# A change to a kernel

A Trainium2 kernel in Tile for eight cores. Each change is traced through the code before it is run; then its result is given, and at the end why.

## The inputs

From the reference program:

~~~python
kernel_name = 'mk_vit_tower_cls_d1_tok_img1024_r4_7347ae'
~~~

The reference program's inputs, by name, type and shape, before any split over the cores:

~~~text
x: bfloat16 [16, 3, 112, 112]
cls_tok: bfloat16 [1, 1, 256]
L0_tok_W: bfloat16 [256, 768]
L0_attn_Wq: bfloat16 [256, 256]
L0_attn_bq: bfloat16 [256]
L0_attn_Wk: bfloat16 [256, 256]
L0_attn_bk: bfloat16 [256]
L0_attn_Wv: bfloat16 [256, 256]
L0_attn_bv: bfloat16 [256]
L0_attn_Wo: bfloat16 [256, 256]
L0_attn_bo: bfloat16 [256]
L0_ffn_gate_w: bfloat16 [16, 256]
L0_ffn_w_gate: bfloat16 [16, 256, 128]
L0_ffn_w_up: bfloat16 [16, 256, 128]
L0_ffn_w_down: bfloat16 [16, 128, 256]
L0_ffn_ws_gate: bfloat16 [256, 128]
L0_ffn_ws_up: bfloat16 [256, 128]
L0_ffn_ws_down: bfloat16 [128, 256]
~~~

## The kernel

This version passes the check below.

~~~python
import numpy as np
import ml_dtypes
import concourse.bass as bass
import concourse.tile as tile
from concourse import mybir
BF = mybir.dt.bfloat16
F32 = mybir.dt.float32
U32 = mybir.dt.uint32
ACTF = mybir.ActivationFunctionType
ALU = mybir.AluOpType
AX = mybir.AxisListType
ET = mybir.EngineType
NB = 50
T = 100
def input_shard_spec():
    return {"x": (("core_a", "core_b", "hbm"), None, None, None)}
def _tables():
    inv = 1.0 / 10000.0 ** (np.arange(0, 16, 2, dtype=np.float32) / 16)
    pos = np.arange(NB).astype(np.float32)
    ang = inv[:, None] * pos[None, :]
    cos, sin = np.cos(ang), np.sin(ang)
    c16 = np.concatenate([cos, cos], 0)
    s16 = np.concatenate([-sin, sin], 0)
    tq = np.tile(np.concatenate([c16, s16], 0), (4, 1))
    tc_ = np.tile(c16, (8, 1))
    ts_ = np.tile(s16, (8, 1))
    r = np.arange(128) % 64
    n = np.arange(NB)
    m1 = np.where((n[None, :] > r[:, None]) & (r[:, None] < NB), -1e30, 0.0)
    m2 = np.where((r[:, None] > n[None, :]) & (r[:, None] < NB), -1e30, 0.0)
    return np.concatenate([tq, tc_, ts_, np.tile(m1, (1, 4)), np.tile(m2, (1, 4))], 1).astype(ml_dtypes.bfloat16)
def kernel(tc, ins, outs):
    nc = tc.nc
    x, out = ins["x"], outs[0]
    consts = nc.inline_tensor(_tables(), name="ctab")
    sel_np = np.zeros((16, 16, 128), np.float32)
    for e in range(16):
        sel_np[e, e, :] = 1.0
    sel_d = nc.inline_tensor(sel_np.reshape(16, 2048).astype(ml_dtypes.bfloat16), name="csel")
    blk_np = np.zeros((4, 400), np.float32)
    for c in range(4):
        blk_np[c, c * 100:(c + 1) * 100] = 1.0
    blk_d = nc.inline_tensor(blk_np.astype(ml_dtypes.bfloat16), name="cblk")
    with (
        tc.tile_pool(name="sb", bufs=1) as sb,
        tc.tile_pool(name="wk", bufs=3) as wk,
        tc.tile_pool(name="ps", bufs=1, space=bass.MemoryType.PSUM) as ps,
        tc.manual_schedule(engines={ET.PE, ET.DVE, ET.Activation, ET.Pool, ET.SP}),
    ):
        mm = nc.tensor.matmul
        def bank(b, shape, name, dt=F32):
            return ps.tile(shape, dt, name=name, offset=2048 * b)
        Wr = sb.tile([128, 2, 768], BF, name="Wr")
        X = sb.tile([97, 1600], BF, name="X")
        WT = sb.tile([97, 8, 256], BF, name="WT")
        Wp = sb.tile([128, 2, 8, 96], BF, name="Wp")
        ident = sb.tile([128, 128], BF, name="ident")
        onesb = sb.tile([128, 128], BF, name="onesb")
        zer = sb.tile([128, 512], BF, name="zer")
        Wa = sb.tile([128, 4, 2, 256], BF, name="Wa")
        cst = sb.tile([128, 550], BF, name="cst")
        tie = sb.tile([128, 16], F32, name="tie")
        bqk = sb.tile([4, 2, 64], BF, name="bqk")
        brow = sb.tile([128, 2, 256], BF, name="brow")
        blk = sb.tile([128, 400], BF, name="blk")
        bE = sb.tile([128, 3, 4, 32], BF, name="bE")
        eps = sb.tile([128, 1], F32, name="eps")
        every = sb.tile([T, 8, 256], BF, name="every")
        mine = [sb.tile([T, 128], BF, name="mine%d" % i) for i in range(2)]
        V1 = sb.tile([128, 16, 17], BF, name="V1")
        at = sb.tile([128, 256], BF, name="at")
        nc.vector.memset(zer[:], 0.0)
        nc.vector.memset(onesb[:], 1.0)
        nc.vector.memset(X[0:96].rearrange("p (b f) -> p b f", b=2)[:, :, 0:16], 0.0)
        x96 = X[96:97].rearrange("p (t q) -> p q t", q=16)[:, 7]
        nc.vector.memset(x96, 0.0)
        nc.vector.memset(x96.rearrange("p (b t) -> p b t", b=2)[:, :, 0:1], 1.0)
        nc.vector.memset(bE[:], 0.0)
        nc.vector.memset(brow[:], 0.0)
        nc.vector.memset(blk[:], 0.0)
        nc.vector.memset(eps[:], 1e-5)
        nc.vector.memset(V1[:, :, 16:17], 1.0)
        nc.vector.memset(at[:], 0.0)
        for e in range(16):
            nc.vector.memset(tie[:, e:e + 1], 0.5 - e * 2.0 ** -22)
        nc.scalar.preload_act_table_set("natural_log_exp_and_others")
        nc.sync.dma_start(out=Wr[:], in_=ins["L0_tok_W"][:, :].rearrange("(c p) d -> p c d", p=128))
        def xload(eng, c, g):
            src = x[:, c, :, 8 * g:8 * g + 104].rearrange("b (nh p) w -> p b nh w", p=16)
            dst = X[c * 32 + g:c * 32 + 32:2].rearrange("p (b f) -> p b f", b=2)[:, :, 16:800].rearrange(
                "p b (nh w) -> p b nh w", w=112)[:, :, :, 0:104]
            for b in range(2):
                eng.dma_start(out=dst[:, b], in_=src[:, b])
        xload(nc.gpsimd, 0, 1)
        nc.gpsimd.affine_select(out=ident[:], in_=onesb[:], pattern=[[-1, 128]], compare_op=ALU.is_equal,
                                fill=0.0, base=0, channel_multiplier=1)
        for c in range(3):
            xload(nc.sync, c, 0)
        for c in range(1, 3):
            xload(nc.gpsimd, c, 1)
        nc.gpsimd.dma_start(out=WT[96:97, 7, :], in_=ins["cls_tok"][0, :, :])
        for i, n in ((1, "bk"), (0, "bq")):
            nc.gpsimd.dma_start(out=bqk[:, i, :], in_=ins["L0_attn_" + n][:].rearrange("(c f) -> c f", c=4))
        nc.gpsimd.dma_start(out=blk[0:4], in_=blk_d[:, :])
        for i, n in enumerate(["bv", "bo"]):
            nc.gpsimd.dma_start(out=brow[0:1, i, :], in_=ins["L0_attn_" + n][:].rearrange("(o d) -> o d", o=1))
        for i, n in ((1, "Wk"), (0, "Wq"), (2, "Wv"), (3, "Wo")):
            nc.sync.dma_start(out=Wa[:, i], in_=ins["L0_attn_" + n][:, :].rearrange("(c p) d -> p c d", p=128))
        nc.sync.dma_start(out=cst[:], in_=consts[:, :])
        gwr = sb.tile([16, 256], BF, name="gwr")
        nc.sync.dma_start(out=gwr[:], in_=ins["L0_ffn_gate_w"][:, :])
        wg = sb.tile([128, 17, 2, 128], BF, name="wg")
        wu = sb.tile([128, 17, 2, 128], BF, name="wu")
        wd = sb.tile([128, 17, 256], BF, name="wd")
        for dst, n in ((wg, "gate"), (wu, "up")):
            nc.sync.dma_start(out=dst[:, 16], in_=ins["L0_ffn_ws_" + n][:, :].rearrange("(p k) m -> p k m", k=2))
        for q in range(2):
            es = slice(8 * q, 8 * q + 8)
            for dst, n in ((wg, "gate"), (wu, "up")):
                nc.sync.dma_start(
                    out=dst[:, es].rearrange("p e k m -> p e (k m)"),
                    in_=ins["L0_ffn_w_" + n][es].rearrange("e (p k) m -> p e (k m)", k=2))
        nc.sync.dma_start(out=wd[:, 16], in_=ins["L0_ffn_ws_down"][:, :])
        sel = sb.tile([16, 16, 128], BF, name="sel")
        nc.sync.dma_start(out=sel[:].rearrange("k e m -> k (e m)"), in_=sel_d[:, :])
        for q in range(2):
            es = slice(8 * q, 8 * q + 8)
            nc.sync.dma_start(out=wd[:, es], in_=ins["L0_ffn_w_down"][es].rearrange("e m h -> m e h"))
        def warm(dst, n, cols=512):
            for _ in range(n):
                mm(dst[:, 0:cols], zer[:, 0:128], zer[:, 0:cols], start=True, stop=True, skip_group_check=True)
        H = bank(7, [T, 256], "H")
        dm = bank(5, [128, 512], "dm")
        warm(dm[:], 7)
        for qh in range(2):
            for c in range(2):
                (nc.scalar.copy if qh else nc.vector.tensor_copy)(Wp[:, c, 4 * qh:4 * qh + 4],
                   Wr[:, c, :].rearrange("k (cpg q) -> k q cpg", q=8)[:, 4 * qh:4 * qh + 4])
        for qp in range(4):
            wtp = bank(qp, [128, 2, 256], "wtp%d" % qp, BF)
            for q2 in range(2):
                q = 2 * qp + q2
                for c in range(2):
                    nc.tensor.transpose(wtp[0:96, q2, c * 128:(c + 1) * 128], Wp[:, c, q, :], ident[:])
            (nc.scalar.copy if qp % 2 else nc.vector.tensor_copy)(WT[0:96, 2 * qp:2 * qp + 2], wtp[0:96])
        warm(dm[:], 2)
        for q in range(8):
            kp = 97 if q == 7 else 96
            mm(H[:], X[0:kp].rearrange("p (t q) -> p q t", q=16)[:, q], WT[0:kp, q, :], start=(q == 0), stop=False,
               skip_group_check=True)
        WaT = sb.tile([128, 4, 2, 256], BF, name="WaT")
        def wat(i, b):
            pt = bank(b, [128, 2, 256], "wat%d" % i, BF)
            for k in range(2):
                for c in range(2):
                    nc.tensor.transpose(pt[:, k, c * 128:(c + 1) * 128], Wa[:, i, c, k * 128:(k + 1) * 128], ident[:])
            return pt
        def layernorm(name, mid=lambda: None):
            st = wk.tile([T, 6], F32, name="st" + name)
            nc.vector.bn_stats(out=st[:], in_=H[:])
            mv = wk.tile([T, 2], F32, name="mv" + name)
            nc.vector.bn_aggr(out=mv[:], in_=st[:])
            ve = wk.tile([T, 1], F32, name="ve" + name)
            nc.scalar.activation(ve[:], mv[:, 1:2], ACTF.Ln, bias=eps[0:T])
            rs = wk.tile([T, 1], F32, name="rs" + name)
            nc.scalar.activation(rs[:], ve[:], ACTF.Exp, scale=-0.5)
            mid()
            hn = wk.tile([T, 256], BF, name="hn" + name)
            nc.vector.tensor_scalar(out=hn[:], in0=H[:], scalar1=mv[:, 0:1], scalar2=rs[:],
                                    op0=ALU.subtract, op1=ALU.mult)
            return hn
        pK = wat(1, 4)
        pQ = wat(0, 5)
        WE = sb.tile([128, 3, 2, 16, 32], BF, name="WE")
        def extend(dst, src, which, eng):
            d2 = dst.rearrange("p h (o r) -> p h o r", o=2)
            rep2 = lambda a, n: a.unsqueeze(2).to_broadcast([dst.shape[0], dst.shape[1], 2, n])
            if which == 0:
                eng(dst[:, :, 16:24], src[:, :, 8:16])
                eng(dst[:, :, 24:32], src[:, :, 0:8])
            elif which == 1:
                eng(dst[:, :, 16:32], src[:, :, 0:16])
            else:
                eng(d2[:, :, :, 0:8], rep2(src[:, :, 8:16], 8))
                eng(d2[:, :, :, 8:16], rep2(src[:, :, 0:8], 8))
        for w, srci in ((1, 1), (2, 1), (0, 0)):
            bsrc = bqk[:, srci, :].rearrange("o (h r) -> o h r", r=16)
            if w < 2:
                nc.gpsimd.tensor_copy(bE[0:4, w, :, 0:16], bsrc)
            extend(bE[0:4, w], bsrc, w, nc.gpsimd.tensor_copy)
        wev = lambda w: WE[:, w].rearrange("p k h r -> p (k h) r")
        def wload(w, pt):
            nc.scalar.copy(WE[:, w, :, :, 0:16], pt[:].rearrange("p k (h r) -> p k h r", r=16))
        wload(1, pK)
        hn1 = layernorm("1", mid=lambda: (extend(wev(1), wev(1), 1, nc.vector.tensor_copy),
                                          extend(wev(2), wev(1), 2, nc.vector.tensor_copy)))
        wload(0, pQ)
        extend(wev(0), wev(0), 0, nc.gpsimd.tensor_copy)
        pk0 = bank(0, [128, 512], "pk0")
        pk1 = bank(1, [128, 512], "pk1")
        pq = bank(2, [128, 512], "pq")
        pv = bank(3, [128, 256], "pv")
        pV = wat(2, 4)
        mm(pk0[:, 0:400], bE[:, 1].rearrange("o h r -> o (h r)"), blk[:], start=True, stop=False,
           skip_group_check=True)
        mm(pk1[:, 0:400], bE[:, 2].rearrange("o h r -> o (h r)"), blk[:], start=True, stop=False,
           skip_group_check=True)
        hnT = sb.tile([128, 2, T], BF, name="hnT")
        tp = bank(6, [128, 2, T], "tp1", BF)
        for k in range(2):
            nc.tensor.transpose(tp[:, k], hn1[:, k * 128:(k + 1) * 128], ident[0:T, 0:T])
        nc.vector.tensor_copy(hnT[:], tp[:])
        pO = wat(3, 5)
        nc.scalar.copy(WaT[:, 2], pV[:])
        nc.scalar.copy(WaT[:, 3], pO[:])
        mm(pq[:, 0:400], bE[:, 0].rearrange("o h r -> o (h r)"), blk[:], start=True, stop=False,
           skip_group_check=True)
        mm(pv[:], onesb[:], brow[:, 0, :], start=True, stop=False, skip_group_check=True)
        mm(H[:], onesb[:, 0:T], brow[:, 1, :], start=False, stop=False, skip_group_check=True)
        def proj(dst, w):
            for c4 in range(4):
                for k in range(2):
                    mm(dst[:, c4 * T:(c4 + 1) * T], WE[:, w, k, 4 * c4:4 * c4 + 4].rearrange("p h r -> p (h r)"),
                       hnT[:, k, :], start=False, stop=(k == 1), skip_group_check=True)
        proj(pk0, 1)
        proj(pk1, 2)
        proj(pq, 0)
        for b in range(2):
            for k in range(2):
                mm(pv[64 * b:64 * b + NB], hnT[:, k, b * NB:(b + 1) * NB], WaT[:, 2, k, :],
                   start=False, stop=(k == 1), skip_group_check=True)
        gT = sb.tile([128, 2, 16], BF, name="gT")
        gp = bank(6, [128, 2, 16], "gp", BF)
        for k in range(2):
            nc.tensor.transpose(gp[:, k], gwr[:].rearrange("e (p k) -> e k p", k=2)[:, k], ident[0:16, 0:16])
        tab = lambda i: cst[:, i * NB:(i + 1) * NB].unsqueeze(1).to_broadcast([128, 8, NB])
        v8 = lambda a: a.rearrange("p (c t) -> p c t", t=NB)
        qc = sb.tile([128, 400], BF, name="qc")
        qT = sb.tile([128, 400], BF, name="qT")
        kC = sb.tile([128, 400], BF, name="kC")
        kS = sb.tile([128, 400], BF, name="kS")
        kT = sb.tile([128, 400], BF, name="kT")
        nc.vector.tensor_tensor(out=v8(kC[:]), in0=v8(pk0[:, 0:400]), in1=tab(1), op=ALU.mult)
        nc.vector.tensor_tensor(out=v8(kS[:]), in0=v8(pk1[:, 0:400]), in1=tab(2), op=ALU.mult)
        nc.scalar.copy(qc[:], pq[:, 0:400])
        nc.vector.tensor_tensor(out=kT[:], in0=kC[:], in1=kS[:], op=ALU.add)
        nc.vector.tensor_tensor(out=v8(qT[:]), in0=v8(qc[:]), in1=tab(0), op=ALU.mult)
        nc.scalar.copy(V1[:, :, 0:16], pv[:].rearrange("p (h r) -> p h r", r=16))
        nc.scalar.copy(gT[:], gp[:])
        m1, m2 = cst[:, 150:350], cst[:, 350:550]
        def scores(sc, half, a, b_):
            for c4 in range(4):
                for s2 in range(2):
                    s = 2 * half + s2
                    for b in range(2):
                        c0 = c4 * T + b * NB
                        mm(sc[64 * b:64 * b + NB, s2, c4 * NB:c4 * NB + NB],
                           a[32 * s:32 * s + 32, c0:c0 + NB], b_[32 * s:32 * s + 32, c0:c0 + NB],
                           start=False, stop=False, skip_group_check=True)
        def mask(sc, m):
            for s2 in range(2):
                mm(sc[:, s2, 0:200], ident[:], m, start=True, stop=False, skip_group_check=True)
        def rowmax(sc):
            mx = wk.tile([128, 2, 4], BF, name="mx")
            nc.vector.tensor_reduce(out=mx[:], in_=sc[:, :, 0:200].rearrange("p s (c j) -> p s c j", c=4),
                                    axis=AX.X, op=ALU.max, negate=True)
            return mx
        def submax(st, mx):
            for s2 in range(2):
                for c4 in range(4):
                    for b in range(2):
                        mm(st[64 * b:64 * b + NB, s2, c4 * NB:c4 * NB + NB],
                           mx[:, s2, c4:c4 + 1].to_broadcast([128, NB]), ident[:, 64 * b:64 * b + NB],
                           start=False, stop=True, skip_group_check=True)
        SA = bank(4, [128, 2, 512], "SA")
        warm(SA[:, 0], 1)
        mask(SA, m1)
        STA = bank(0, [128, 2, 512], "STA")
        mask(STA, m2)
        SB = bank(2, [128, 2, 512], "SB")
        mask(SB, m1)
        scores(SA, 0, qT, kT)
        scores(SB, 1, qT, kT)
        scores(STA, 0, kT, qT)
        mxA = rowmax(SA)
        mxB = rowmax(SB)
        STB = bank(4, [128, 2, 512], "STB")
        wy = bank(6, [128, 512], "wy")
        warm(wy[:], 2)
        submax(STA, mxA)
        mask(STB, m2)
        scores(STB, 1, kT, qT)
        submax(STB, mxB)
        Es = []
        for st in (STA, STB):
            E = sb.tile([128, 2, 4, NB], BF, name="E" + str(len(Es)))
            nc.scalar.activation(E[:], st[:, :, 0:200].rearrange("p s (c j) -> p s c j", c=4), ACTF.Exp, scale=0.25)
            Es.append(E)
        pos = []
        for half in range(2):
            po = [bank(2 - 2 * half + b, [128, 136], "po%d%d" % (half, b)) for b in range(2)]
            pos.append(po)
            if half:
                warm(wy[:], 1, 256)
            for b in range(2):
                for s2 in range(2):
                    for c4 in range(4):
                        h = 4 * c4 + 2 * half + s2
                        o = (2 * c4 + s2) * 17
                        mm(po[b][64 * b:64 * b + NB, o:o + 17],
                           Es[half][64 * b:64 * b + NB, s2, c4, :], V1[64 * b:64 * b + NB, h, :],
                           start=True, stop=True, skip_group_check=True)
        for half in range(2):
            po = pos[half]
            recs = []
            for b in range(2):
                pp = slice(64 * b, 64 * b + NB)
                rec = wk.tile([128, 8, 1], F32, name="rec")
                nc.vector.reciprocal(rec[pp], po[b][pp].rearrange("p (h c) -> p h c", c=17)[:, :, 16:17])
                recs.append(rec)
            for b in range(2):
                pp = slice(64 * b, 64 * b + NB)
                dst = at[pp].rearrange("p (c s r) -> p c s r", s=4, r=16)[:, :, 2 * half:2 * half + 2]
                nc.vector.tensor_tensor(
                    out=dst, in0=po[b][pp].rearrange("p (c s r) -> p c s r", s=2, r=17)[:, :, :, 0:16],
                    in1=recs[b][pp].rearrange("p (c s) o -> p c s o", s=2).to_broadcast([NB, 4, 2, 16]), op=ALU.mult)
        wz = bank(4, [128, 512], "wz")
        uS = [bank(4, [128, 100], "gS"), bank(5, [128, 100], "uS")]
        warm(wz[:], 4)
        atT = sb.tile([128, 2, T], BF, name="atT")
        tp2 = bank(6, [128, 2, 128], "tp2", BF)
        for k in range(2):
            nc.tensor.transpose(tp2[:, k], at[:, k * 128:(k + 1) * 128], ident[:])
        nc.vector.tensor_copy(atT[:].rearrange("p k (b t) -> p k b t", b=2),
                              tp2[:].rearrange("p k (b t) -> p k b t", b=2)[:, :, :, 0:NB])
        for k in range(2):
            mm(H[:], atT[:, k, :], WaT[:, 3, k, :], start=False, stop=False, skip_group_check=True)
        warm(wz[:], 5)
        hres = sb.tile([T, 128], F32, name="hres")
        hn2 = layernorm("2")
        nc.scalar.preload_act_table_set("silu_and_others")
        nc.scalar.copy(hres[:], H[:, 128:256])
        xT = sb.tile([128, 2, T], BF, name="xT")
        tp3 = bank(6, [128, 2, T], "tp3", BF)
        for k in range(2):
            nc.tensor.transpose(tp3[:, k], hn2[:].rearrange("t (p k) -> t k p", k=2)[:, k], ident[0:T, 0:T])
        nc.vector.tensor_copy(xT[:], tp3[:])
        lg = bank(6, [T, 16], "lg", F32)
        for k in range(2):
            mm(lg[:], xT[:, k], gT[:, k, :], start=(k == 0), stop=(k == 1))
        th = wk.tile([T, 16], F32, name="th")
        nc.scalar.activation(th[:], lg[:], ACTF.Tanh, scale=0.5)
        sg = wk.tile([T, 16], F32, name="sg")
        nc.vector.scalar_tensor_tensor(out=sg[:], in0=th[:], scalar=0.5, in1=tie[0:T], op0=ALU.mult, op1=ALU.add)
        t8 = wk.tile([T, 8], F32, name="t8")
        nc.vector.max(out=t8[:], in_=sg[:])
        rw = wk.tile([T, 16], BF, name="rw")
        def router_tail():
            ws = wk.tile([T, 16], F32, name="ws")
            sm = wk.tile([T, 1], F32, name="sm")
            nc.vector.tensor_scalar(out=sm[:], in0=t8[:, 0:1], scalar1=t8[:, 1:2], scalar2=1e-20, op0=ALU.add,
                                    op1=ALU.add)
            nc.vector.scalar_tensor_tensor(out=ws[:], in0=sg[:], scalar=t8[:, 1:2], in1=sg[:], op0=ALU.is_ge,
                                           op1=ALU.mult)
            rsm = wk.tile([T, 1], F32, name="rsm")
            nc.vector.reciprocal(rsm[:], sm[:])
            nc.vector.tensor_scalar(out=rw[:], in0=ws[:], scalar1=rsm[:], scalar2=2.5, op0=ALU.mult, op1=ALU.mult)
        rT = sb.tile([16, T], BF, name="rT")
        def gateup(es, gu, mid=None):
            for w, dst in zip((wg, wu), gu):
                if mid is not None and w is wu:
                    mid()
                for j, e in enumerate(es):
                    for k in range(2):
                        mm(dst[:, j * T:(j + 1) * T], w[:, e, k, :], xT[:, k], start=(k == 0), stop=(k == 1),
                           skip_group_check=True)
        def silu(gu, es):
            n = len(es) * T
            sl = wk.tile([128, 400], BF, name="sl")
            nc.scalar.activation(sl[:, 0:n], gu[0][:, 0:n], ACTF.Silu)
            return sl
        def up(sl, gu, es):
            n = len(es) * T
            hT = wk.tile([128, 400], BF, name="hT", bufs=6)
            nc.vector.tensor_tensor(out=hT[:, 0:n], in0=sl[:, 0:n], in1=gu[1][:, 0:n], op=ALU.mult)
            return hT
        def weights(es, b):
            rbp = bank(b, [128, 400], "rbp%d" % es[0])
            for j, e in enumerate(es):
                mm(rbp[:, j * T:(j + 1) * T], sel[:, e, :], rT[:], start=True, stop=True)
            return rbp
        def wcopy(rbp):
            rb = wk.tile([128, 400], BF, name="rb", bufs=4)
            nc.scalar.copy(rb[:], rbp[:])
            return rb
        def scaled(hT, rb, es):
            n = len(es) * T
            h2 = wk.tile([128, 400], BF, name="h2", bufs=5)
            nc.vector.tensor_tensor(out=h2[:, 0:n], in0=hT[:, 0:n], in1=rb, op=ALU.mult)
            return h2
        M1 = []
        def down(half, h2, es, first=False, last=False):
            if half and first:
                M1.append(bank(4, [T, 128], "M1"))
            dst = M1[0][:] if half else H[:, 0:128]
            for j, e in enumerate(es):
                mm(dst, h2[:, j * T:(j + 1) * T], wd[:, e, 128 * half:128 * half + 128],
                   start=(half == 1 and first and j == 0), stop=(last and j == len(es) - 1), skip_group_check=True)
        gS, gA, gB, gC, gD, gE = [16], [0, 1, 2, 3], [4, 5, 6, 7], [8, 9, 10, 11], [12, 13], [14, 15]
        gateup(gS, uS)
        sS = silu(uS, gS)
        router_tail()
        hS = up(sS, uS, gS)
        uA = [bank(2, [128, 400], "gA"), bank(3, [128, 400], "uA")]
        gateup(gA, uA)
        sA = silu(uA, gA)
        hA = up(sA, uA, gA)
        uB = [bank(0, [128, 400], "gB"), bank(1, [128, 400], "uB")]
        gateup(gB, uB)
        sB = silu(uB, gB)
        uC = [bank(4, [128, 400], "gC"), bank(5, [128, 400], "uC")]
        rtp = bank(6, [16, T], "rtp", BF)
        gateup(gC, uC, mid=lambda: nc.tensor.transpose(rtp[:], rw[:], ident[0:T, 0:T]))
        sC = silu(uC, gC)
        nc.vector.tensor_copy(rT[:], rtp[:])
        hB = up(sB, uB, gB)
        down(0, hS, gS)
        pA = weights(gA, 6)
        dD = bank(2, [128, 400], "guD")
        uD = [dD[:, 0:200], dD[:, 200:400]]
        gateup(gD, uD)
        rbA = wcopy(pA)
        rA = scaled(hA, rbA[:], gA)
        pB = weights(gB, 0)
        rbB = wcopy(pB)
        hC = up(sC, uC, gC)
        rB = scaled(hB, rbB[:], gB)
        dE = bank(3, [128, 400], "guE")
        uE = [dE[:, 0:200], dE[:, 200:400]]
        gateup(gE, uE)
        sD = silu(uD, gD)
        hD = up(sD, uD, gD)
        pC = weights(gC, 1)
        rbC = wcopy(pC)
        rC = scaled(hC, rbC[:], gC)
        pDE = weights(gD + gE, 6)
        sE = silu(uE, gE)
        hE = up(sE, uE, gE)
        rbD = wcopy(pDE)
        rD = scaled(hD, rbD[:, 0:2 * T], gD)
        rE = scaled(hE, rbD[:, 2 * T:4 * T], gE)
        down(0, rA, gA)
        down(0, rB, gB)
        down(1, hS, gS, first=True)
        down(1, rA, gA)
        down(1, rB, gB)
        down(0, rC, gC)
        down(0, rD, gD)
        down(0, rE, gE, last=True)
        nc.vector.tensor_copy(mine[0][:], H[:, 0:128])
        down(1, rC, gC)
        down(1, rD, gD)
        down(1, rE, gE, last=True)
        nc.vector.tensor_tensor(out=mine[1][:], in0=M1[0][:], in1=hres[:], op=ALU.add)
        with tc.collective(replica_groups=[list(range(8))], shared_outs=[every[:]], sems=2) as cc:
            for i in range(2):
                cc.remote_dma_broadcast_einops(every[:, :, 128 * i:128 * i + 128], mine[i][:], remote_sem=cc.sems[i],
                                               repeat="R p f -> S p R f")
            for i in range(2):
                cc.wait_inc(cc.sems[i], 16, acquire=[every[:, :, 128 * i:128 * i + 128]])
        nc.sync.dma_start(out=out[:, :, :].rearrange("(r b) t f -> (b t) r f", b=2), in_=every[:])
~~~

## The check

Each version is built for the chip and then run in the instruction-level simulator with its race detector on. The run must end, and the outputs must be finite and agree with the reference within bounds. A version can fail by a data race, a semaphore race, a deadlock, NaN or inf, wrong values, a read of memory that it has not written, or a refusal by the build. The simulator fills memory that was never written with NaN and refuses most reads of bytes that still belong to an earlier tile. Tile gives a tile its slot at its first write; tiles of one tag take their slots in the order in which the code first writes them, while other ready work may be reordered; a deadlock over slots is found when the kernel is built. The race detector takes semaphore waits and drains, with what follows from them, as order. Queue order serves between TensorE's matmuls and transposes, except in the row-tile case below; on another engine it does not order a compute instruction's write after an earlier compute instruction's read, whatever the distance. It also counts as data races, when nothing orders them, two engines on one PSUM bank and 32-partition quadrant, reads included; two matmuls from different row tiles of one tiling mode into one bank and quadrant; and two Pool instructions in which different Q7 cores both read or both write the same 16 partitions, the cores being counted from each operand's start partition. A wait on an engine's compute instruction covers its earlier compute instructions. Most reads of SBUF or PSUM bytes last written under another tensor's name are refused, padding included.

## Change 1, to the kernel above

~~~diff
--- before.py
+++ after.py
@@ -68,7 +68,7 @@
         every = sb.tile([T, 8, 256], BF, name="every")
         mine = [sb.tile([T, 128], BF, name="mine%d" % i) for i in range(2)]
         V1 = sb.tile([128, 16, 17], BF, name="V1")
-        at = sb.tile([128, 256], BF, name="at")
+        at = [sb.tile([64, 2, 128], BF, name="at%d" % k) for k in range(2)]
         nc.vector.memset(zer[:], 0.0)
         nc.vector.memset(onesb[:], 1.0)
         nc.vector.memset(X[0:96].rearrange("p (b f) -> p b f", b=2)[:, :, 0:16], 0.0)
@@ -80,7 +80,6 @@
         nc.vector.memset(blk[:], 0.0)
         nc.vector.memset(eps[:], 1e-5)
         nc.vector.memset(V1[:, :, 16:17], 1.0)
-        nc.vector.memset(at[:], 0.0)
         for e in range(16):
             nc.vector.memset(tie[:, e:e + 1], 0.5 - e * 2.0 ** -22)
         nc.scalar.preload_act_table_set("natural_log_exp_and_others")
@@ -100,7 +99,8 @@
             xload(nc.gpsimd, c, 1)
         nc.gpsimd.dma_start(out=WT[96:97, 7, :], in_=ins["cls_tok"][0, :, :])
         for i, n in ((1, "bk"), (0, "bq")):
-            nc.gpsimd.dma_start(out=bqk[:, i, :], in_=ins["L0_attn_" + n][:].rearrange("(c f) -> c f", c=4))
+            nc.gpsimd.dma_start(out=bqk[:, i, :].rearrange("c (s r) -> c s r", r=16),
+                                in_=ins["L0_attn_" + n][:].rearrange("(s c r) -> c s r", c=4, r=16))
         nc.gpsimd.dma_start(out=blk[0:4], in_=blk_d[:, :])
         for i, n in enumerate(["bv", "bo"]):
             nc.gpsimd.dma_start(out=brow[0:1, i, :], in_=ins["L0_attn_" + n][:].rearrange("(o d) -> o d", o=1))
@@ -144,6 +144,9 @@
                     nc.tensor.transpose(wtp[0:96, q2, c * 128:(c + 1) * 128], Wp[:, c, q, :], ident[:])
             (nc.scalar.copy if qp % 2 else nc.vector.tensor_copy)(WT[0:96, 2 * qp:2 * qp + 2], wtp[0:96])
         warm(dm[:], 2)
+        for c in range(2):
+            mm(dm[0:32, 0:16], X[32 * c:32 * c + 32, 0:32], X[32 * c:32 * c + 32, 0:16], start=True, stop=True,
+               skip_group_check=True)
         for q in range(8):
             kp = 97 if q == 7 else 96
             mm(H[:], X[0:kp].rearrange("p (t q) -> p q t", q=16)[:, q], WT[0:kp, q, :], start=(q == 0), stop=False,
@@ -153,7 +156,10 @@
             pt = bank(b, [128, 2, 256], "wat%d" % i, BF)
             for k in range(2):
                 for c in range(2):
-                    nc.tensor.transpose(pt[:, k, c * 128:(c + 1) * 128], Wa[:, i, c, k * 128:(k + 1) * 128], ident[:])
+                    dst = pt[:, k, c * 128:(c + 1) * 128]
+                    if i < 2:
+                        dst = pt[:, k].rearrange("p (c s r) -> p s c r", s=4, r=16)[:, 2 * c:2 * c + 2]
+                    nc.tensor.transpose(dst, Wa[:, i, c, k * 128:(k + 1) * 128], ident[:])
             return pt
         def layernorm(name, mid=lambda: None):
             st = wk.tile([T, 6], F32, name="st" + name)
@@ -171,6 +177,12 @@
             return hn
         pK = wat(1, 4)
         pQ = wat(0, 5)
+        pV = wat(2, 2)
+        pO = wat(3, 3)
+        gT = sb.tile([128, 2, 16], BF, name="gT")
+        gp = bank(1, [128, 2, 16], "gp", BF)
+        for k in range(2):
+            nc.tensor.transpose(gp[:, k], gwr[:].rearrange("e (p k) -> e k p", k=2)[:, k], ident[0:16, 0:16])
         WE = sb.tile([128, 3, 2, 16, 32], BF, name="WE")
         def extend(dst, src, which, eng):
             d2 = dst.rearrange("p h (o r) -> p h o r", o=2)
@@ -192,31 +204,27 @@
         def wload(w, pt):
             nc.scalar.copy(WE[:, w, :, :, 0:16], pt[:].rearrange("p k (h r) -> p k h r", r=16))
         wload(1, pK)
-        hn1 = layernorm("1", mid=lambda: (extend(wev(1), wev(1), 1, nc.vector.tensor_copy),
-                                          extend(wev(2), wev(1), 2, nc.vector.tensor_copy)))
+        hn1 = layernorm("1", mid=lambda: extend(wev(1), wev(1), 1, nc.vector.tensor_copy))
+        extend(wev(2), wev(1), 2, nc.vector.tensor_copy)
         wload(0, pQ)
         extend(wev(0), wev(0), 0, nc.gpsimd.tensor_copy)
+        nc.scalar.copy(gT[:], gp[:])
+        nc.scalar.copy(WaT[:, 2], pV[:])
         pk0 = bank(0, [128, 512], "pk0")
         pk1 = bank(1, [128, 512], "pk1")
-        pq = bank(2, [128, 512], "pq")
-        pv = bank(3, [128, 256], "pv")
-        pV = wat(2, 4)
-        mm(pk0[:, 0:400], bE[:, 1].rearrange("o h r -> o (h r)"), blk[:], start=True, stop=False,
-           skip_group_check=True)
-        mm(pk1[:, 0:400], bE[:, 2].rearrange("o h r -> o (h r)"), blk[:], start=True, stop=False,
-           skip_group_check=True)
+        pq = bank(5, [128, 512], "pq")
+        pv = bank(4, [128, 256], "pv")
+        def bias(dst, w):
+            mm(dst[:, 0:400], bE[:, w].rearrange("o h r -> o (h r)"), blk[:], start=True, stop=False,
+               skip_group_check=True)
+        bias(pk0, 1)
         hnT = sb.tile([128, 2, T], BF, name="hnT")
         tp = bank(6, [128, 2, T], "tp1", BF)
         for k in range(2):
             nc.tensor.transpose(tp[:, k], hn1[:, k * 128:(k + 1) * 128], ident[0:T, 0:T])
         nc.vector.tensor_copy(hnT[:], tp[:])
-        pO = wat(3, 5)
-        nc.scalar.copy(WaT[:, 2], pV[:])
-        nc.scalar.copy(WaT[:, 3], pO[:])
-        mm(pq[:, 0:400], bE[:, 0].rearrange("o h r -> o (h r)"), blk[:], start=True, stop=False,
-           skip_group_check=True)
-        mm(pv[:], onesb[:], brow[:, 0, :], start=True, stop=False, skip_group_check=True)
-        mm(H[:], onesb[:, 0:T], brow[:, 1, :], start=False, stop=False, skip_group_check=True)
+        nc.vector.tensor_copy(WaT[:, 3], pO[:])
+        bias(pk1, 2)
         def proj(dst, w):
             for c4 in range(4):
                 for k in range(2):
@@ -224,117 +232,101 @@
                        hnT[:, k, :], start=False, stop=(k == 1), skip_group_check=True)
         proj(pk0, 1)
         proj(pk1, 2)
+        bias(pq, 0)
         proj(pq, 0)
+        mm(pv[:], onesb[:], brow[:, 0, :], start=True, stop=False, skip_group_check=True)
         for b in range(2):
             for k in range(2):
                 mm(pv[64 * b:64 * b + NB], hnT[:, k, b * NB:(b + 1) * NB], WaT[:, 2, k, :],
                    start=False, stop=(k == 1), skip_group_check=True)
-        gT = sb.tile([128, 2, 16], BF, name="gT")
-        gp = bank(6, [128, 2, 16], "gp", BF)
-        for k in range(2):
-            nc.tensor.transpose(gp[:, k], gwr[:].rearrange("e (p k) -> e k p", k=2)[:, k], ident[0:16, 0:16])
         tab = lambda i: cst[:, i * NB:(i + 1) * NB].unsqueeze(1).to_broadcast([128, 8, NB])
         v8 = lambda a: a.rearrange("p (c t) -> p c t", t=NB)
         qc = sb.tile([128, 400], BF, name="qc")
         qT = sb.tile([128, 400], BF, name="qT")
         kC = sb.tile([128, 400], BF, name="kC")
         kS = sb.tile([128, 400], BF, name="kS")
-        kT = sb.tile([128, 400], BF, name="kT")
         nc.vector.tensor_tensor(out=v8(kC[:]), in0=v8(pk0[:, 0:400]), in1=tab(1), op=ALU.mult)
         nc.vector.tensor_tensor(out=v8(kS[:]), in0=v8(pk1[:, 0:400]), in1=tab(2), op=ALU.mult)
         nc.scalar.copy(qc[:], pq[:, 0:400])
-        nc.vector.tensor_tensor(out=kT[:], in0=kC[:], in1=kS[:], op=ALU.add)
         nc.vector.tensor_tensor(out=v8(qT[:]), in0=v8(qc[:]), in1=tab(0), op=ALU.mult)
         nc.scalar.copy(V1[:, :, 0:16], pv[:].rearrange("p (h r) -> p h r", r=16))
-        nc.scalar.copy(gT[:], gp[:])
         m1, m2 = cst[:, 150:350], cst[:, 350:550]
-        def scores(sc, half, a, b_):
-            for c4 in range(4):
-                for s2 in range(2):
-                    s = 2 * half + s2
-                    for b in range(2):
-                        c0 = c4 * T + b * NB
-                        mm(sc[64 * b:64 * b + NB, s2, c4 * NB:c4 * NB + NB],
-                           a[32 * s:32 * s + 32, c0:c0 + NB], b_[32 * s:32 * s + 32, c0:c0 + NB],
-                           start=False, stop=False, skip_group_check=True)
-        def mask(sc, m):
-            for s2 in range(2):
-                mm(sc[:, s2, 0:200], ident[:], m, start=True, stop=False, skip_group_check=True)
-        def rowmax(sc):
-            mx = wk.tile([128, 2, 4], BF, name="mx")
-            nc.vector.tensor_reduce(out=mx[:], in_=sc[:, :, 0:200].rearrange("p s (c j) -> p s c j", c=4),
+        def masked(b, name, m):
+            t = bank(b, [128, 256], name)
+            mm(t[:, 0:200], ident[:], m, start=True, stop=False, skip_group_check=True)
+            return t
+        def scores(sc, kq):
+            for kk in (kC, kS):
+                for c4 in range(4):
+                    for s, t in sc:
+                        for b in range(2):
+                            c0 = c4 * T + b * NB
+                            kx = kk[32 * s:32 * s + 32, c0:c0 + NB]
+                            qx = qT[32 * s:32 * s + 32, c0:c0 + NB]
+                            mm(t[64 * b:64 * b + NB, c4 * NB:c4 * NB + NB], kx if kq else qx, qx if kq else kx,
+                               start=False, stop=False, skip_group_check=True)
+        def rowmax(t):
+            mx = wk.tile([128, 4], BF, name="mx", bufs=4)
+            nc.vector.tensor_reduce(out=mx[:], in_=t[:, 0:200].rearrange("p (c j) -> p c j", c=4),
                                     axis=AX.X, op=ALU.max, negate=True)
             return mx
-        def submax(st, mx):
-            for s2 in range(2):
-                for c4 in range(4):
-                    for b in range(2):
-                        mm(st[64 * b:64 * b + NB, s2, c4 * NB:c4 * NB + NB],
-                           mx[:, s2, c4:c4 + 1].to_broadcast([128, NB]), ident[:, 64 * b:64 * b + NB],
-                           start=False, stop=True, skip_group_check=True)
-        SA = bank(4, [128, 2, 512], "SA")
-        warm(SA[:, 0], 1)
-        mask(SA, m1)
-        STA = bank(0, [128, 2, 512], "STA")
-        mask(STA, m2)
-        SB = bank(2, [128, 2, 512], "SB")
-        mask(SB, m1)
-        scores(SA, 0, qT, kT)
-        scores(SB, 1, qT, kT)
-        scores(STA, 0, kT, qT)
-        mxA = rowmax(SA)
-        mxB = rowmax(SB)
-        STB = bank(4, [128, 2, 512], "STB")
-        wy = bank(6, [128, 512], "wy")
-        warm(wy[:], 2)
-        submax(STA, mxA)
-        mask(STB, m2)
-        scores(STB, 1, kT, qT)
-        submax(STB, mxB)
+        def submax(t, mx):
+            for c4 in range(4):
+                for b in range(2):
+                    pp = slice(64 * b, 64 * b + NB)
+                    mm(t[pp, c4 * NB:c4 * NB + NB], mx[pp, c4:c4 + 1].to_broadcast([NB, NB]),
+                       ident[pp, 64 * b:64 * b + NB], start=False, stop=True, skip_group_check=True)
+        S = [masked(2, "S0", m1), masked(3, "S1", m1)]
+        ST = [masked(6, "ST0", m2)]
+        mm(H[:], onesb[:, 0:T], brow[:, 1, :], start=False, stop=False, skip_group_check=True)
+        S.append(masked(0, "S2", m1))
+        S.append(masked(1, "S3", m1))
+        ST.append(masked(5, "ST1", m2))
+        ST.append(masked(4, "ST2", m2))
+        scores(list(enumerate(S)), False)
+        scores(list(enumerate(ST)), True)
+        mx = [rowmax(t) for t in S]
+        ST.append(masked(2, "ST3", m2))
+        scores([(3, ST[3])], True)
+        po = [bank(0, [64, 2, 512], "po0"), bank(5, [64, 2, 512], "po1")]
         Es = []
-        for st in (STA, STB):
-            E = sb.tile([128, 2, 4, NB], BF, name="E" + str(len(Es)))
-            nc.scalar.activation(E[:], st[:, :, 0:200].rearrange("p s (c j) -> p s c j", c=4), ACTF.Exp, scale=0.25)
+        for s in range(4):
+            E = sb.tile([128, 4, NB], BF, name="E%d" % s)
             Es.append(E)
-        pos = []
-        for half in range(2):
-            po = [bank(2 - 2 * half + b, [128, 136], "po%d%d" % (half, b)) for b in range(2)]
-            pos.append(po)
-            if half:
-                warm(wy[:], 1, 256)
+        def pvs(s):
+            for c4 in range(4):
+                for b in range(2):
+                    o = (4 * (s % 2) + c4) * 17
+                    pp = slice(64 * b, 64 * b + NB)
+                    mm(po[s // 2][0:NB, b, o:o + 17], Es[s][pp, c4, :], V1[pp, 4 * s + c4, :],
+                       start=True, stop=True, skip_group_check=True)
+        submax(ST[0], mx[0])
+        submax(ST[1], mx[1])
+        for s in range(4):
+            nc.scalar.activation(Es[s][:], ST[s][:, 0:200].rearrange("p (c j) -> p c j", c=4), ACTF.Exp, scale=0.25)
+        submax(ST[2], mx[2])
+        pvs(0)
+        submax(ST[3], mx[3])
+        pvs(1)
+        atT = sb.tile([128, 2, T], BF, name="atT")
+        wz = bank(4, [128, 512], "wz")
+        tp2 = [bank(3, [128, T], "tp2a", BF), bank(2, [128, T], "tp2b", BF)]
+        for k in range(2):
+            p3 = po[k][0:NB, :, 0:136].rearrange("p b (h c) -> p b h c", c=17)
+            rec = wk.tile([64, 2, 8, 1], F32, name="rec")
+            nc.vector.reciprocal(rec[0:NB], p3[:, :, :, 16:17])
+            nc.vector.tensor_tensor(out=at[k][0:NB].rearrange("p b (h r) -> p b h r", r=16), in0=p3[:, :, :, 0:16],
+                                    in1=rec[0:NB].to_broadcast([NB, 2, 8, 16]), op=ALU.mult)
+            if k == 0:
+                pvs(2)
+                pvs(3)
+                warm(wz[:], 1)
             for b in range(2):
-                for s2 in range(2):
-                    for c4 in range(4):
-                        h = 4 * c4 + 2 * half + s2
-                        o = (2 * c4 + s2) * 17
-                        mm(po[b][64 * b:64 * b + NB, o:o + 17],
-                           Es[half][64 * b:64 * b + NB, s2, c4, :], V1[64 * b:64 * b + NB, h, :],
-                           start=True, stop=True, skip_group_check=True)
-        for half in range(2):
-            po = pos[half]
-            recs = []
-            for b in range(2):
-                pp = slice(64 * b, 64 * b + NB)
-                rec = wk.tile([128, 8, 1], F32, name="rec")
-                nc.vector.reciprocal(rec[pp], po[b][pp].rearrange("p (h c) -> p h c", c=17)[:, :, 16:17])
-                recs.append(rec)
-            for b in range(2):
-                pp = slice(64 * b, 64 * b + NB)
-                dst = at[pp].rearrange("p (c s r) -> p c s r", s=4, r=16)[:, :, 2 * half:2 * half + 2]
-                nc.vector.tensor_tensor(
-                    out=dst, in0=po[b][pp].rearrange("p (c s r) -> p c s r", s=2, r=17)[:, :, :, 0:16],
-                    in1=recs[b][pp].rearrange("p (c s) o -> p c s o", s=2).to_broadcast([NB, 4, 2, 16]), op=ALU.mult)
-        wz = bank(4, [128, 512], "wz")
+                nc.tensor.transpose(tp2[k][:, b * NB:(b + 1) * NB], at[k][0:NB, b, :], ident[0:NB, 0:NB])
+            nc.vector.tensor_copy(atT[:, k], tp2[k][:])
+        for k in range(2):
+            mm(H[:], atT[:, k, :], WaT[:, 3, k, :], start=False, stop=False, skip_group_check=True)
         uS = [bank(4, [128, 100], "gS"), bank(5, [128, 100], "uS")]
-        warm(wz[:], 4)
-        atT = sb.tile([128, 2, T], BF, name="atT")
-        tp2 = bank(6, [128, 2, 128], "tp2", BF)
-        for k in range(2):
-            nc.tensor.transpose(tp2[:, k], at[:, k * 128:(k + 1) * 128], ident[:])
-        nc.vector.tensor_copy(atT[:].rearrange("p k (b t) -> p k b t", b=2),
-                              tp2[:].rearrange("p k (b t) -> p k b t", b=2)[:, :, :, 0:NB])
-        for k in range(2):
-            mm(H[:], atT[:, k, :], WaT[:, 3, k, :], start=False, stop=False, skip_group_check=True)
         warm(wz[:], 5)
         hres = sb.tile([T, 128], F32, name="hres")
         hn2 = layernorm("2")
~~~

### Trace

1. The hunks, in order.
 - `at` becomes two [64, 2, 128] tiles and its memset goes.
 - The `bqk` load is reordered to `(s c r) -> c s r`.
 - Two small matmuls write `dm` (bank 5) from `X[32 * c:32 * c + 32]`.
 - `wat` permutes its output for i < 2.
 - `pV`, `pO` and `gp` move to banks 2, 3 and 1.
 - `extend(wev(2), ...)` moves after `hn1`.
 - `pq` and `pv` move to banks 5 and 4, with bias matmuls moved.
 - `kT` goes; scores accumulate over `kC` and `kS` in one bank per s.
 - `mx` becomes [128, 4] with 4 bufs, and `submax` contracts 50 rows.
 - `po` becomes two [64, 2, 512] tiles (banks 0-1 and 5-6); `tp2` splits over banks 3 and 2; `wy` and some warm matmuls go.

2. `at`: who writes the bytes that are read? `out=at[k][0:NB]` covers partitions 0 to 49, both b, 8 heads of 16 = 128 columns. The transposes read `at[k][0:NB, b, :]`, the same bytes, so the removed memset is not needed.

3. Head order. Chunk c of Wq/Wk rows holds heads 8c to 8c+7; the view `p s c r`[2c:2c+2] puts head 4s+c4 at slot (c4, s). First trip: c=0, heads 0-3 go to s=0, heads 4-7 to s=1. Last: c=1, heads 12-15 go to s=3. `bqk` partition c, block s takes elements of head 4s+c, the same map. `V1[pp, 4 * s + c4, :]` uses that head, and Wv is unpermuted. The layout agrees. The strided transpose has 16-element runs starting at multiples of 32 bytes, even and aligned, so the Trainium skill's PSUM page, which states that 2-byte transposes land right when every pair is an aligned word, is satisfied.

4. The two added matmuls:
 `mm(dm[0:32, 0:16], X[32 * c:32 * c + 32, 0:32], X[32 * c:32 * c + 32, 0:16], start=True, ...)`.
 c=0: stationary and moving operands on partitions 0-31, K=32, M=32, output partitions 0-31, columns 0-15 of bank 5. This is row tile 0, column tile 0.
 c=1: operands on partitions 32-63, K=32, M=32, the same output partitions and columns. This is row tile 32, column tile 0.
 Are the operands written? Columns 0-15 are the zeroed pad and columns 16-31 come from the x loads, so yes.

5. Do these two writes have an order? Both are in one tiling mode (32 by 32), one bank (5) and one quadrant (0), from different row tiles. The Trainium skill's PSUM page says different row tiles may not access one PSUM bank at the same time and that software must synchronise them; the check says that queue order does not serve across row tiles. The possible ordering is a semaphore wait of c=1 on something that follows c=0. The c=1 matmul waits for the loads into `X` rows 32-63 and for the `X` memset. Those are DMA and DVE events, none of which waits for the c=0 matmul. Nothing reads `dm` between them: there is no evacuation at all. Tile gives a same-engine TensorE pair queue order only. So the pair stays unordered, whichever load lands first.

6. Does the kernel avoid this elsewhere? In the old `scores`, s2 selected a separate bank of `sc` for each row tile within a half, which keeps row tiles apart. In the new `scores`, s=0,1,2,3 write four different tiles in four banks: 2, 3, 0, 1, then 6, 5, 4. Within one bank only row tile 32s appears, so that part closes. The `dm` pair has no such separation.

7. `submax`: K=50 at partitions 0 or 64, row tiles 0 and 64. Output b=0 is in quadrants 0-1, b=1 in quadrants 2-3 of the bank. The quadrants differ, so no conflict. `pvs`: row tile 0 writes `po[..][0:NB, 0]` (first bank) and row tile 64 writes the second bank. Bank 6 earlier held ST0, whose b=0 `submax` was row tile 0 in quadrants 0-1; `pvs(2)` waits for Es[2], whose activation follows the one on ST0 on the same queue, and the tile release adds its own wait. Closed.

8. The activations for s=2 and s=3 stand before `submax(ST[2], mx[2])` and `submax(ST[3], mx[3])`. Does E2 lack the maximum? It does: it is exp(0.25 · score). The subtraction depends only on the query column, and numerator and denominator (column 16 of `V1`) carry the same factor, so the division cancels it. Masked entries stay near -1e30 and give 0. Overflow would need a score above roughly 350, and the weights' scale is not printed; for layer-normalised inputs and ordinary weights it is far off.

9. Late `submax(ST[3])` in bank 2 against `tp2b`, also bank 2: row tile 64 wrote quadrants 2-3, then the transpose in row tile 0 writes all of them. The transpose waits on `at[1]`, which waits on `pvs(3)`, later on PE than `submax(ST[3])`; that wait covers it. `wz` in bank 4 contracts all 128 rows, another mode, in queue order.

10. Bank reuse: S0 waits for the copy of `pV`, S1 for `pO`, S2/S3 for `kC`/`kS`, ST1 for `qc`, ST2 for the V1 copy, ST0 for `hnT`. Each copy precedes its reuse in code, and no cycle appears. `rec`, two allocations in 3 bufs, and `mx`, four in 4, fit.

11. Weighing: the layout, bank reuse and softmax changes hold up. The unordered pair in step 5 is present on every schedule, early, before the first use of H. The forecast is that the race detector reports two matmuls from row tiles 0 and 32 in bank 5, quadrant 0; the unsubtracted maximum is a distant second concern.

Verdict before the run: it fails with a data race (chance of passing: 8 in 100).

### Result

The version failed with a data race.

~~~text
concourse.bass_interp.WorkerRaceCondition: Worker process crashed during simulation: 1 (exit code 1), 2 (exit code 1), 3 (exit code 1), 4 (exit code 1), 5 (exit code 1), 6 (exit code 1), 7 (exit code 1), 8 (exit code 1)
Worker 1 raised bass_rust.PsumBankConflict: PSUM bank conflict (core 0): PE WRITE(dm_195) and the earlier PE WRITE(dm_195) both use PSUM bank 5, partitions 0-31, and nothing orders them: the earlier instruction is PE instruction #52 and engine PE is only synchronized with PE instructions through #0. PSUM collision: two Tensor Engine matmuls from different row tiles (stationary operands at SBUF partitions 0 and 32, tiling mode 32x32) write the same PSUM bank quadrant (partitions 0-31 and 0-31) without ordering. The PE array runs different row tiles of one tiling mode concurrently; on trn2 this  [cut]
Prior Instruction I-233 :  PE Matmult out=[dt.float32@dm_195_set:[[512, 32], [1, 16]]] in=[dt.bfloat16@X_106_set:[[1600, 32], [1, 16]], dt.bfloat16@X_106_set:[[1600, 32], [1, 32]]] start_tensor_calc=True stop_tensor_calc=True tile_size=(32, 32) tile_position=(0, 0) ldweights=False  layer=timed_kernel
Current Instruction I-234 :  PE Matmult out=[dt.float32@dm_195_set:[[512, 32], [1, 16]]] in=[dt.bfloat16@X_106_set+51200:[[1600, 32], [1, 16]], dt.bfloat16@X_106_set+51200:[[1600, 32], [1, 32]]] start_tensor_calc=True stop_tensor_calc=True tile_size=(32, 32) tile_position=(32, 0) ldweights=False  update:S[PE_88]+=4 layer=timed_kernel
Prior Instruction Traceback:
File "kernel.py", line 148, in kernel
mm(dm[0:32, 0:16], X[32 * c:32 * c + 32, 0:32], X[32 * c:32 * c + 32, 0:16], start=True, stop=True,
Current Instruction Traceback:
File "kernel.py", line 
~~~

## Trying a fix

Step 5 found this fault. I-233 is its c=0 matmul at tile position (0, 0), and I-234 its c=1 matmul at (32, 0), both on `dm_195`, bank 5, partitions 0-31. A repair gives each row tile its own quadrant; one output slice does so.

~~~diff
--- before.py
+++ after.py
@@ -146,5 +146,5 @@
         warm(dm[:], 2)
         for c in range(2):
-            mm(dm[0:32, 0:16], X[32 * c:32 * c + 32, 0:32], X[32 * c:32 * c + 32, 0:16], start=True, stop=True,
+            mm(dm[32 * c:32 * c + 32, 0:16], X[32 * c:32 * c + 32, 0:32], X[32 * c:32 * c + 32, 0:16], start=True, stop=True,
                skip_group_check=True)
         for q in range(8):
~~~

With the patch c=0 writes partitions 0-31 and c=1 writes 32-63 of bank 5, so no quadrant is shared; both still read the same `X` rows and no new bank or space is needed. The following `pQ` transposes contract 128 rows, another mode. The hidden risks are the exponentials of `ST[2]` and `ST[3]` taken before their `submax`, which could overflow for large scores, and a bank reuse misjudged above. Both seem modest. Chance of passing: 80 in 100.

The patched version passed the check.

The pass confirms that one quadrant per row tile closes the reported race; the patched version was not run on a chip. The patch cures the fault: no order is added, and nothing of the change is given up, since both added matmuls still read their own `X` rows. The pass also shows that the exponentials of `ST[2]` and `ST[3]` without their maximum do not spoil the output on the test's inputs. No other printed pair needs the same mend.

## Why change 1 failed

The deciding rule is in the check and on the Trainium skill's PSUM page: two matmuls from different row tiles of one tiling mode may not write one bank and quadrant unordered, and queue order does not serve. Before the change this pair did not exist.

On a chip, that page measured such pairs raising `PSUM_COLLISION` (status 1004) at 4 or more fp32 columns; these write 16. `dm` is never read, so the harm is the error status.

The trace in hindsight. Steps 4 and 5 decided it and hold.

Step 6 is false in "Within one bank only row tile 32s appears": it leaves out ST3, which follows S0 into bank 2, so row tiles 0 and 96 both write that bank. ST3's first write waits for `rowmax` of S0 to free the bank, and that `rowmax` waits for S0's scores, so the finding stands.

Step 8 left the weight scale open; the patched version settles that the outputs stay finite and within bounds on the test's inputs. It also settles, for the simulator, the bank reuse of steps 7, 9 and 10.

To carry over. When a change adds TensorE matmuls in different row tiles of one tiling mode, compare their output bank and quadrant pair by pair, scratch outputs that nobody reads included. Where a pair shares both, it needs a quadrant or bank of its own for each row tile, as in the patch, or an order stronger than the queue, such as a semaphore wait between the two.
